# A change to a kernel

A Trainium2 kernel in raw Bass. Each change is traced through the code before it is run; then its result is given, and at the end why.

## The inputs

From the reference program:

~~~python
kernel_name = 'mk_dlrm_tower_d1_rec_r8_f6bb90'
~~~

The reference program's inputs, by name, type and shape:

~~~text
r_dense_output: float32 [2048, 128]
ids: int32 [2048, 26]
tbl_0: float32 [1000, 128]
tbl_1: float32 [12500, 128]
tbl_2: float32 [1000, 128]
tbl_3: float32 [125000, 128]
tbl_4: float32 [1250, 128]
tbl_5: float32 [1000, 128]
tbl_6: float32 [1000, 128]
tbl_7: float32 [12500, 128]
tbl_8: float32 [1000, 128]
tbl_9: float32 [1000, 128]
tbl_10: float32 [1250, 128]
tbl_11: float32 [12500, 128]
tbl_12: float32 [1000, 128]
tbl_13: float32 [12500, 128]
tbl_14: float32 [1000, 128]
tbl_15: float32 [1250, 128]
tbl_16: float32 [1000, 128]
tbl_17: float32 [1000, 128]
tbl_18: float32 [1250, 128]
tbl_19: float32 [1000, 128]
tbl_20: float32 [1000, 128]
tbl_21: float32 [1000, 128]
tbl_22: float32 [12500, 128]
tbl_23: float32 [1000, 128]
tbl_24: float32 [1250, 128]
tbl_25: float32 [1000, 128]
W_top1: float32 [607, 512]
b_top1: float32 [512]
W_top2: float32 [512, 256]
b_top2: float32 [256]
W_top3: float32 [256, 1]
~~~

## The kernel

This version passes the check below.

~~~python
import concourse.bass as bass
from concourse import mybir
from contextlib import ExitStack
TILE, TILES, QUADS = 128, 2, 4
ONE_HOT = 8
def dlrm_tower_kernel(nc, dense, ids, ids_hot, tables, tables_hot, w_top1, b_top1, w_top2, b_top2, w_top3, out):
    fp32 = mybir.dt.float32
    fp32r = mybir.dt.float32r
    i32 = mybir.dt.int32
    ALU = mybir.AluOpType
    ACT = mybir.ActivationFunctionType
    P = 128
    D = dense.shape[1]
    B = dense.shape[0]
    NX = len(tables_hot)
    NGV = len(tables) + 1
    F = NGV + NX
    J, Q = QUADS, 32
    N = P * TILES
    R = TILES * Q
    U = B // N
    GROUPS = [range(g, min(g + 4, NGV)) for g in range(0, NGV, 4)]
    NG = len(GROUPS)
    QB = 16
    NP = F * (F - 1) // 2
    ZC = 3
    ZP = NP // ZC
    OFF = [f * (F - 1) - f * (f - 1) // 2 for f in range(F)]
    H1, H2 = w_top1.shape[1], w_top2.shape[1]
    M1, M2 = H1 // P, H2 // P
    V = tables_hot[0].shape[0]
    VC = 8
    VP = V // VC
    T_STEPS = [(0, 1), (2, 3), (4,)]
    ORDER = [("V", 0), ("O", 0), ("V", 1), ("O", 1), ("V", 2), ("G", (0, 0)), ("Z", 0), ("O", 2), ("G", (0, 1)),
             ("T", (1, 0)), ("L1", 0), ("T", (1, 1)), ("O", 3), ("T", (1, 2)), ("L1", 1), ("O", 4), ("D", 0),
             ("G", (1, 0)), ("L2", 0), ("O", 5), ("L2", 1), ("T", (0, 0)), ("O", 6), ("T", (0, 1)), ("G", (1, 1)),
             ("O", 7), ("L3", 0), ("T", (0, 2))]
    T_FIRST = [3, 5, 6]
    assert NX % 2 == 0 and NX == 8 and TILES * NG % 2 == 0 and NP % ZC == 0 and V == VC * VP
    assert M1 == 4 and M2 == 2 and U * N == B and U > 3
    VB = 3
    VF = [range(f, min(f + 2 * VB, F - 1)) for f in range(0, F - 1, 2 * VB)]
    assert F % 2 == 1
    V_STEPS = [(0, 1), (2, 3), (4,)]
    Z0 = len(VF)
    Z_BATCHES = [(0, 1), (2,)]
    L10 = Z0 + 2
    L11, L20 = L10 + 1, L10 + 2
    L30 = L20 + 2
    NB = L30 + 1
    assert NB % 2 == 0 and Z0 == 5
    ctx = ExitStack()
    with ctx:
        def sb_(name, shape, dt=fp32):
            return ctx.enter_context(nc.sbuf_tensor(name, shape, dt))
        def sem(name):
            return ctx.enter_context(nc.semaphore(name))
        idx = [sb_(f"idx{s}", [P, NGV - 1], i32) for s in range(2)]
        emb = [sb_(f"emb{s}", [P, NGV, D]) for s in range(2)]
        embT = sb_("embT", [P, TILES, P * F + 32 - F])
        hotT = sb_("hotT", [P, NX, N])
        idx_hot = sb_("idx_hot", [P, NX, N], i32)
        row_i = sb_("row_i", [P, VC], i32)
        row = sb_("row", [P, VC])
        hot = [sb_(f"hot{s}", [VP, VC, N], fp32r) for s in range(2)]
        tab_hi = sb_("tab_hi", [VP, NX, VC, D], fp32r)
        tab_lo = sb_("tab_lo", [VP, NX, VC, D], fp32r)
        denseT = sb_("denseT", [P, J, R])
        dense_hi = sb_("dense_hi", [P, N], fp32r)
        dense_lo = sb_("dense_lo", [P, N], fp32r)
        gram = sb_("gram", [P, F, R])
        pairs = sb_("pairs", [R, J, NP])
        pairs_hi = sb_("pairs_hi", [ZP, ZC, N], fp32r)
        pairs_lo = sb_("pairs_lo", [ZP, ZC, N], fp32r)
        h1 = sb_("h1", [P, M1, N])
        stage = [h1[:, :, :].rearrange("p m n -> p (m n)"), gram[:, :, :].rearrange("p f r -> p (f r)")[:, 0:M1 * N]]
        assert VC * D <= M1 * N <= F * R
        h1_hi = sb_("h1_hi", [P, M1, N], fp32r)
        h1_lo = sb_("h1_lo", [P, M1, N], fp32r)
        h2 = sb_("h2", [P, M2, N])
        y = sb_("y", [1, N])
        wz_hi = sb_("wz_hi", [ZP, ZC, H1], fp32r)
        wz_lo = sb_("wz_lo", [ZP, ZC, H1], fp32r)
        wd = sb_("wd", [P, H1])
        wd_hi = sb_("wd_hi", [P, H1], fp32r)
        wd_lo = sb_("wd_lo", [P, H1], fp32r)
        w2_hi = sb_("w2_hi", [P, M1, H2], fp32r)
        w2_lo = sb_("w2_lo", [P, M1, H2], fp32r)
        w3 = sb_("w3", [P, M2])
        b1 = sb_("b1", [P, M1])
        b2 = sb_("b2", [P, M2])
        ident = sb_("ident", [P, P])
        def bank(name):
            return ctx.enter_context(nc.psum_tensor(name, [P, 512], fp32))
        tp = [bank(f"tp{i}") for i in range(2)]
        op = bank("op")
        ip = bank("ip")
        gp = [bank(f"gp{i}") for i in range(2)]
        wp = [bank(f"wp{i}") for i in range(2)]
        s_ident = sem("s_ident")
        s_zero = sem("s_zero")
        s_pad = sem("s_pad")
        s_rowi = sem("s_rowi")
        s_row = sem("s_row")
        s_stage = [sem(f"s_stage{s}") for s in range(2)]
        s_hi = sem("s_hi")
        s_lo = sem("s_lo")
        s_wd = sem("s_wd")
        s_small = sem("s_small")
        s_idx = [sem(f"s_idx{s}") for s in range(2)]
        s_dense = [sem(f"s_dense{s}") for s in range(2)]
        s_emb = [[sem(f"s_emb{s}_{g}") for g in range(NG)] for s in range(2)]
        s_idx_hot = sem("s_idx_hot")
        ip_full = sem("ip_full")
        hot_made = sem("hot_made")
        op_full = sem("op_full")
        op_free = sem("op_free")
        hot_moved = sem("hot_moved")
        tp_full = [sem(f"tp_full{b}") for b in range(2)]
        tp_free = [sem(f"tp_free{b}") for b in range(2)]
        gp_full = [sem(f"gp_full{b}") for b in range(2)]
        gp_free = [sem(f"gp_free{b}") for b in range(2)]
        wp_full = [sem(f"wp_full{b}") for b in range(2)]
        wp_free = [sem(f"wp_free{b}") for b in range(2)]
        dense_hi_done = sem("dense_hi_done")
        h1_half = sem("h1_half")
        dense_cut = sem("dense_cut")
        pairs_cut = sem("pairs_cut")
        h1_cut = sem("h1_cut")
        h1_done = sem("h1_done")
        s_out = sem("s_out")
        TU = TILES * NG // 2
        GU = TILES
        WU = NB // 2
        def wait(eng, semaphore, value):
            if not isinstance(value, int) or value > 0:
                eng.wait_ge(semaphore, value)
        def units(eng, unit):
            unit(0)
            with eng.Fori(1, U - 2) as u:
                unit(u)
            unit(U - 2)
            unit(U - 1)
        def before(u, a):
            return not isinstance(u, int) or 0 <= u + a < U
        def alone(u):
            return isinstance(u, int) and u == U - 1
        STAGED = NX + 4
        W_STEPS = {("V", 0): NX, ("Z", 0): NX + 1, ("L1", 0): NX + 2, ("L1", 1): NX + 3}
        def staged_in(k):
            return (k % 2, 16 * (k // 2 + 1)) if k < NX else (0, 16 * (NX // 2 + k - NX + (2 if k == NX + 3 else 1)))
        block = ctx.enter_context(nc.Block())
        @block.sync
        def _(sp):
            def load_tile(u, t):
                at = u * N + t * P
                sp.dma_start(idx[t][:, :], ids[bass.ds(at, P), :]).then_inc(s_idx[t], 16)
                sp.dma_start(emb[t][:, 0, :], dense[bass.ds(at, P), :]).then_inc(s_dense[t], 16)
            def load_idx_hot(v):
                sp.dma_start(idx_hot[:, :, :], ids_hot[bass.ds(v, 1), :].to_broadcast([P, NX * N])
                             .rearrange("p (x n) -> p x n", n=N)).then_inc(s_idx_hot, 16)
            def load_stage(k):
                s, _ = staged_in(k)
                if k < NX:
                    if k >= 2:
                        sp.wait_ge(s_lo, k - 1)
                    sp.dma_start(stage[s][0:VP, :], tables_hot[k].rearrange("(p c) d -> p (c d)", c=VC)).then_inc(s_stage[s], 16)
                    return
                sp.wait_ge(s_lo, k)
                if k == NX:
                    sp.dma_start(stage[s][0:ZP, :], w_top1[D:D + 2 * ZP, :].rearrange("(c p) n -> p c n", p=ZP)
                                 ).then_inc(s_stage[s], 16)
                elif k == NX + 1:
                    sp.dma_start(stage[s][0:ZP, 0:H1], w_top1[D + 2 * ZP:D + NP, :]).then_inc(s_stage[s], 16)
                elif k == NX + 2:
                    sp.dma_start(stage[s][:, :], w_top2.rearrange("(k p) n -> p k n", p=P)).then_inc(s_stage[s], 16)
                else:
                    sp.dma_start(stage[s][:, 0:H1], w_top1[0:D, :]).then_inc(s_stage[s], 16)
                    sp.dma_start(stage[s][:, H1:2 * H1], w_top1[D + NP:, :]).then_inc(s_stage[s], 16)
            load_tile(0, 0)
            load_idx_hot(0)
            load_tile(0, 1)
            for k in range(NX):
                load_stage(k)
            sp.dma_start(w3[:, :], w_top3).then_inc(s_small, 16)
            sp.dma_start(b1[:, :], b_top1).then_inc(s_small, 16)
            sp.dma_start(b2[:, :], b_top2).then_inc(s_small, 16)
            sp.wait_ge(hot_made, NX)
            load_idx_hot(1)
            load_stage(NX)
            def unit(u):
                if before(u, 1):
                    for t in range(TILES):
                        n = (t + 1) * NG - 1
                        sp.wait_ge(tp_full[n % 2], u * TU + n // 2 + 1)
                        load_tile(u + 1, t)
                        if not before(u, -1) and t == 0:
                            for k in range(NX + 1, STAGED):
                                load_stage(k)
                if before(u, 2):
                    sp.wait_ge(ip_full, (u + 1) * NX // 2)
                    load_idx_hot(u + 2)
            units(sp, unit)
        @block.gpsimd
        def _(pool):
            nc.gpsimd.memset(ident[:, :], 0.0).then_inc(s_zero, 1)
            nc.gpsimd.iota(row_i[:, :], [[1, VC]], base=0, channel_multiplier=VC).then_inc(s_rowi, 1)
            nc.gpsimd.memset(embT[:, :, P * F:], 0.0).then_inc(s_pad, 1)
            pool.wait_ge(s_zero, 1)
            nc.gpsimd.affine_select(out=ident[:, :], in_=ident[:, :], compare_op=ALU.not_equal, fill=1.0,
                                    base=0, pattern=[[-1, P]], channel_multiplier=1).then_inc(s_ident, 1)
            pool.wait_ge(s_rowi, 1)
            nc.gpsimd.tensor_copy(row[:, :], row_i[:, :]).then_inc(s_row, 1)
            turned = [pool.alloc_register(f"turned{b}") for b in range(2)]
            for b in range(2):
                pool.reg_mov(turned[b], 1)
            def unit(u):
                for t in range(TILES):
                    pool.wait_ge(s_idx[t], u * 16 + 16)
                    for g, vectors in enumerate(GROUPS):
                        b = (t * NG + g) % 2
                        if isinstance(u, int):
                            wait(pool, tp_full[b], (u - 1) * TU + (t * NG + g) // 2 + 1 if u else 0)
                        else:
                            pool.wait_ge(tp_full[b], turned[b])
                            pool.reg_add(turned[b], turned[b], 1)
                        for f in vectors:
                            if f:
                                nc.gpsimd.indirect_dma_start(
                                    emb[t][:, f, :], None, tables[f - 1],
                                    bass.IndirectOffsetOnAxis(ap=idx[t][:, f - 1:f], axis=0),
                                ).then_inc(s_emb[t][g], 16)
            units(pool, unit)
        def part(k):
            s = stage[staged_in(k)[0]]
            if k < NX:
                return s[0:VP, :], tab_hi[:, k, :, :], tab_lo[:, k, :, :]
            if k == NX:
                return s[0:ZP, :], wz_hi[:, 0:2, :], wz_lo[:, 0:2, :]
            if k == NX + 1:
                return s[0:ZP, 0:H1], wz_hi[:, 2, :], wz_lo[:, 2, :]
            if k == NX + 2:
                return s[:, :], w2_hi[:, :, :], w2_lo[:, :, :]
            return wd[:, :], wd_hi[:, :], wd_lo[:, :]
        def flat(ap):
            return ap if len(ap.shape) == 2 else ap.rearrange("p a b -> p (a b)")
        def embT_of(f, n, t):
            return embT[:, t, 0:P * F].rearrange("p (b f) -> p f b", f=F)[:, f:f + n, :]
        def copy_pairs(copy, b, vectors):
            for i, f in enumerate(vectors):
                lot = slice(i % 2 * R, i % 2 * R + R)
                last = copy(pairs[:, :, OFF[f]:OFF[f] + F - 1 - f],
                            wp[b][lot, i // 2 * P:(i // 2 + 1) * P].rearrange("p (j f) -> p j f", f=32)[:, :, f + 1:F])
            return last
        @block.vector
        def _(dve):
            def make_hot(v, k):
                n = v * NX + k
                wait(dve, op_full, n - 1)
                if isinstance(v, int) and v == 0:
                    for c in range(VC):
                        last = nc.vector.tensor_scalar(hot[k % 2][:, c, :], idx_hot[0:VP, k, :], row[0:VP, c:c + 1],
                                                       None, ALU.is_equal)
                    last.then_inc(hot_made, 1)
                    return
                if k % 2 == 0:
                    dve.wait_ge(ip_full, (v - 1) * NX // 2 + k // 2 + 1)
                indices = ip[0:VP, k % 2 * N:(k % 2 + 1) * N]
                nc.vector.tensor_tensor(hot[k % 2][:, :, :], indices.unsqueeze(1).broadcast_to([VP, VC, N]),
                                        row[0:VP, :].unsqueeze(2).broadcast_to([VP, VC, N]),
                                        ALU.is_equal).then_inc(hot_made, 1)
            def cut(k):
                src, hi, lo = part(k)
                if k == STAGED - 1:
                    place, come = staged_in(k)
                    dve.wait_ge(s_stage[place], come)
                    s = stage[place]
                    nc.vector.tensor_tensor(wd[:, :], s[:, 0:H1], s[:, H1:2 * H1], ALU.add).then_inc(s_wd, 1)
                dve.wait_ge(s_hi, k + 1)
                nc.vector.tensor_tensor(flat(lo), flat(src), flat(hi).bitcast(fp32), ALU.subtract).then_inc(s_lo, 1)
            dve.wait_ge(s_row, 1)
            dve.wait_ge(s_idx_hot, 16)
            for k in range(NX):
                make_hot(0, k)
                cut(k)
            make_hot(1, 0)
            make_hot(1, 1)
            def unit(u):
                dve.wait_ge(op_free, (u + 1) * NX)
                if before(u, -1):
                    dve.wait_ge(gp_full[1], u * GU)
                for t in range(TILES):
                    nc.vector.tensor_copy(embT_of(NGV, NX, t), hotT[:, :, t * P:(t + 1) * P]).then_inc(hot_moved, 1)
                for step, a in ORDER:
                    if step == "D":
                        if before(u, -1):
                            dve.wait_ge(wp_full[L11 % 2], (u - 1) * WU + L11 // 2 + 1)
                        cut_dense(u)
                    elif step == "O" and before(u, 1):
                        if a + 2 < NX:
                            make_hot(u + 1, a + 2)
                        elif before(u, 2):
                            make_hot(u + 2, a + 2 - NX)
                    elif before(u, -1):
                        tower(u - 1, step, a)
                    elif (step, a) in W_STEPS:
                        cut(W_STEPS[step, a])
            def cut_dense(u):
                for b in range(2):
                    dve.wait_ge(tp_free[b], (u + 1) * TU)
                src = denseT[:, :, :].rearrange("p j r -> p (j r)")
                nc.vector.tensor_copy(dense_hi[:, :], src).then_inc(dense_hi_done, 1)
                dve.wait_ge(dense_hi_done, u + 1)
                nc.vector.tensor_tensor(dense_lo[:, :], src, dense_hi[:, :].bitcast(fp32), ALU.subtract).then_inc(dense_cut, 1)
            def tower(u, step, a):
                if step == "V":
                    for i in V_STEPS[a]:
                        if alone(u) and i % 2 == 0:
                            dve.wait_ge(wp_full[0], u * WU + i // 2 + 1)
                            copy_pairs(nc.vector.tensor_copy, 0, VF[i]).then_inc(wp_free[0], 1)
                elif step == "Z":
                    for i, chunks in enumerate(Z_BATCHES):
                        b = (Z0 + i) % 2
                        cs = slice(chunks[0], chunks[-1] + 1)
                        dve.wait_ge(pairs_cut, u * 2 + i + 1)
                        nc.vector.tensor_tensor(flat(pairs_lo[:, cs, :]), wp[b][0:ZP, 0:len(chunks) * N],
                                                flat(pairs_hi[:, cs, :]).bitcast(fp32),
                                                ALU.subtract).then_inc(wp_free[b], 1)
                elif step == "L1":
                    dve.wait_ge(h1_cut, u * 2 + a + 1)
                    half = slice(2 * a, 2 * a + 2)
                    nc.vector.tensor_tensor(flat(h1_lo[:, half, :]), flat(h1[:, half, :]),
                                            flat(h1_hi[:, half, :]).bitcast(fp32), ALU.subtract).then_inc(h1_done, 1)
            units(dve, unit)
            for step, a in ORDER:
                if step in ("V", "Z", "L1"):
                    tower(U - 1, step, a)
        @block.scalar
        def _(act):
            def copy(dst, src):
                return nc.scalar.activation(dst, src, ACT.Copy)
            def indices(v, k):
                n = v * NX + k
                act.wait_ge(hot_made, n)
                if k == 0:
                    act.wait_ge(s_idx_hot, v * 16 + 16)
                copy(ip[0:VP, :], flat(idx_hot[0:VP, k:k + 2, :])).then_inc(ip_full, 1)
            def cut(k):
                src, hi, _ = part(k)
                if k < STAGED - 1:
                    place, come = staged_in(k)
                    act.wait_ge(s_stage[place], come)
                else:
                    act.wait_ge(s_wd, 1)
                copy(flat(hi), src).then_inc(s_hi, 1)
            def looked_up(v, k):
                n = v * NX + k
                act.wait_ge(op_full, n + 1)
                copy(hotT[:, k, :], op[:, 0:N]).then_inc(op_free, 1)
            def turned(u, t, part):
                for g in T_STEPS[part]:
                    vectors = GROUPS[g]
                    n = t * NG + g
                    b = n % 2
                    act.wait_ge(tp_full[b], u * TU + n // 2 + 1)
                    if g == 0:
                        if t == 0:
                            wait(act, dense_cut, u)
                        copy(denseT[:, :, t * Q:(t + 1) * Q],
                             tp[b][:, 0:P].rearrange("p (j q) -> p j q", q=Q))
                    copy(embT_of(vectors[0], len(vectors), t),
                         tp[b][:, 0:len(vectors) * P].rearrange("p (f b) -> p f b", b=P)
                         ).then_inc(tp_free[b], 1)
            for k in range(NX):
                cut(k)
                if k:
                    looked_up(0, k - 1)
                if k - 1 in T_FIRST:
                    turned(0, 0, T_FIRST.index(k - 1))
            looked_up(0, NX - 1)
            indices(1, 0)
            act.wait_ge(s_small, 48)
            def unit(u):
                for step, a in ORDER:
                    if step == "O" and a == 0:
                        act.wait_ge(hot_moved, (u + 1) * TILES)
                    if step == "T":
                        t, part = a
                        if t == 1:
                            turned(u, t, part)
                        elif before(u, 1):
                            turned(u + 1, t, part)
                    elif step == "G":
                        t, b = a
                        act.wait_ge(gp_full[b], u * GU + t + 1)
                        at = t * Q + b * QB
                        copy(gram[:, :, at:at + QB].rearrange("p f r -> p r f"),
                             gp[b][:, 0:QB * F].rearrange("p (q f) -> p q f", f=F)).then_inc(gp_free[b], 1)
                    elif step == "O":
                        if before(u, 1):
                            looked_up(u + 1, a)
                            if a % 2 == 0:
                                if a + 2 < NX:
                                    indices(u + 1, a + 2)
                                elif before(u, 2):
                                    indices(u + 2, 0)
                    elif before(u, -1):
                        tower(u - 1, step, a)
                    elif (step, a) in W_STEPS:
                        cut(W_STEPS[step, a])
            def tower(u, step, a):
                if step == "V":
                    for i in V_STEPS[a]:
                        b = i % 2
                        if b == 1 or not alone(u):
                            act.wait_ge(wp_full[b], u * WU + i // 2 + 1)
                            copy_pairs(copy, b, VF[i]).then_inc(wp_free[b], 1)
                elif step == "Z":
                    for i, chunks in enumerate(Z_BATCHES):
                        n = Z0 + i
                        act.wait_ge(wp_full[n % 2], u * WU + n // 2 + 1)
                        copy(flat(pairs_hi[:, chunks[0]:chunks[-1] + 1, :]),
                             wp[n % 2][0:ZP, 0:len(chunks) * N]).then_inc(pairs_cut, 1)
                elif step == "L1":
                    n = L10 + a
                    act.wait_ge(wp_full[n % 2], u * WU + n // 2 + 1)
                    for i in range(2):
                        m = 2 * a + i
                        last = nc.scalar.activation(h1[:, m, :], wp[n % 2][:, i * N:(i + 1) * N], ACT.Relu, bias=b1[:, m:m + 1])
                        last.then_inc([h1_half, wp_free[n % 2]][i], 1)
                    act.wait_ge(h1_half, u * 2 + a + 1)
                    act.wait_ge(wp_free[n % 2], u * WU + n // 2 + 1)
                    half = slice(2 * a, 2 * a + 2)
                    copy(flat(h1_hi[:, half, :]), flat(h1[:, half, :])).then_inc(h1_cut, 1)
                elif step == "L2":
                    n = L20 + a
                    act.wait_ge(wp_full[n % 2], u * WU + n // 2 + 1)
                    nc.scalar.activation(h2[:, a, :], wp[n % 2][:, 0:N], ACT.Relu, bias=b2[:, a:a + 1]).then_inc(wp_free[n % 2], 1)
                elif step == "L3":
                    n = L30
                    act.wait_ge(wp_full[n % 2], u * WU + n // 2 + 1)
                    wait(act, s_out, u * 16)
                    copy(y[:, :], wp[n % 2][0:1, 0:N]).then_inc(wp_free[n % 2], 1)
                    act.wait_ge(wp_free[n % 2], u * WU + n // 2 + 1)
                    act.dma_start(out[bass.ds(u * N, N), :].rearrange("n o -> o n"), y[:, :]).then_inc(s_out, 16)
            act.wait_ge(s_lo, NX)
            units(act, unit)
            for step, a in ORDER:
                if step in ("V", "Z", "L1", "L2", "L3"):
                    tower(U - 1, step, a)
            act.wait_ge(s_out, U * 16)
        @block.tensor
        def _(pe):
            def look_up(v, k):
                n = v * NX + k
                pe.wait_ge(hot_made, n + 1)
                wait(pe, op_free, n)
                if isinstance(v, int) and v == 0:
                    pe.wait_ge(s_lo, k + 1)
                for c in range(VC):
                    for part_of in (tab_hi, tab_lo):
                        last = nc.tensor.matmul(op[:, 0:N], part_of[:, k, c, :], hot[k % 2][:, c, :],
                                                start=(c == 0 and part_of is tab_hi),
                                                stop=(c == VC - 1 and part_of is tab_lo))
                last.then_inc(op_full, 1)
            def products(o, terms):
                all_ = [m for w_hi, w_lo, x_hi, x_lo in terms for m in ((w_hi, x_hi), (w_hi, x_lo), (w_lo, x_hi))]
                for i, (w, x) in enumerate(all_):
                    last = nc.tensor.matmul(o, w, x, start=(i == 0), stop=(i == len(all_) - 1))
                return last
            def turn(u, t, part):
                for g in T_STEPS[part]:
                    vectors = GROUPS[g]
                    n = t * NG + g
                    b = n % 2
                    if g == 0:
                        pe.wait_ge(s_dense[t], u * 16 + 16)
                    rows = 16 * len([f for f in vectors if f])
                    pe.wait_ge(s_emb[t][g], u * rows + rows)
                    wait(pe, tp_free[b], u * TU + n // 2)
                    for i, f in enumerate(vectors):
                        last = nc.tensor.transpose(tp[b][:, i * P:(i + 1) * P], emb[t][:, f, :], ident[:, :])
                    last.then_inc(tp_full[b], 1)
            pe.wait_ge(s_ident, 1)
            pe.wait_ge(s_pad, 1)
            for k in range(NX):
                look_up(0, k)
                if k in T_FIRST:
                    turn(0, 0, T_FIRST.index(k))
            def unit(u):
                for step, a in ORDER:
                    if step == "T":
                        t, part = a
                        if t == 1:
                            turn(u, t, part)
                        elif before(u, 1):
                            turn(u + 1, t, part)
                    elif step == "G":
                        t, b = a
                        if b == 0:
                            for i in range(2):
                                pe.wait_ge(tp_free[i], u * TU + ((t + 1) * NG + 1 - i) // 2)
                            pe.wait_ge(hot_moved, u * TILES + t + 1)
                        wait(pe, gp_free[b], u * GU + t)
                        for j in range(J):
                            for q in range(QB):
                                at = (j * Q + b * QB + q) * F
                                last = nc.tensor.matmul(gp[b][32 * j:32 * j + 32, q * F:(q + 1) * F],
                                                        embT[:, t, at:at + 32], embT[:, t, at:at + F],
                                                        start=True, stop=True)
                        last.then_inc(gp_full[b], 1)
                    elif step == "O":
                        if before(u, 1):
                            look_up(u + 1, a)
                    elif before(u, -1):
                        tower(u - 1, step, a)
            turned = pe.alloc_register("turned")
            pe.reg_mov(turned, (Z0 + 1) // 2)
            def tower(u, step, a):
                if step == "V":
                    if a == 0:
                        for b in range(2):
                            pe.wait_ge(gp_free[b], (u + 1) * GU)
                    for i in V_STEPS[a]:
                        b = i % 2
                        wait(pe, wp_free[b], u * WU + i // 2)
                        for k, f in enumerate(VF[i][::2]):
                            last = nc.tensor.transpose(wp[b][:, k * P:(k + 1) * P],
                                                       gram[:, f:f + 2, :].rearrange("p f r -> p (f r)"), ident[:, :])
                        last.then_inc(wp_full[b], 1)
                elif step == "Z":
                    pe.wait_ge(wp_free[1], u * WU + Z0 // 2)
                    if isinstance(u, int):
                        pe.wait_ge(wp_free[0], u * WU + (Z0 + 1) // 2)
                    else:
                        pe.wait_ge(wp_free[0], turned)
                        pe.reg_add(turned, turned, WU)
                    for i, chunks in enumerate(Z_BATCHES):
                        b = (Z0 + i) % 2
                        for k, c in enumerate(chunks):
                            for j in range(J):
                                last = nc.tensor.transpose(wp[b][0:ZP, k * N + j * R:k * N + (j + 1) * R],
                                                           pairs[:, j, c * ZP:(c + 1) * ZP], ident[0:R, 0:R])
                        last.then_inc(wp_full[b], 1)
                elif step == "L1":
                    n = L10 + a
                    if a == 0:
                        pe.wait_ge(s_lo, STAGED)
                        for b in range(2):
                            pe.wait_ge(wp_free[b], u * WU + (L10 + 1 - b) // 2)
                        pe.wait_ge(dense_cut, u + 1)
                    wait(pe, wp_free[n % 2], u * WU + n // 2)
                    for i in range(2):
                        cols = slice((2 * a + i) * P, (2 * a + i + 1) * P)
                        last = products(wp[n % 2][:, i * N:(i + 1) * N],
                                        [(wd_hi[:, cols], wd_lo[:, cols], dense_hi[:, :], dense_lo[:, :])]
                                        + [(wz_hi[:, c, cols], wz_lo[:, c, cols], pairs_hi[:, c, :], pairs_lo[:, c, :])
                                           for c in range(ZC)])
                    last.then_inc(wp_full[n % 2], 1)
                elif step == "L2":
                    n = L20 + a
                    pe.wait_ge(h1_done, u * 2 + 2)
                    wait(pe, wp_free[n % 2], u * WU + n // 2)
                    cols = slice(a * P, (a + 1) * P)
                    products(wp[n % 2][:, 0:N], [(w2_hi[:, k, cols], w2_lo[:, k, cols], h1_hi[:, k, :], h1_lo[:, k, :])
                                                 for k in range(M1)]).then_inc(wp_full[n % 2], 1)
                elif step == "L3":
                    n = L30
                    for b in range(2):
                        pe.wait_ge(wp_free[b], u * WU + (L30 + 1 - b) // 2)
                    for k in range(M2):
                        last = nc.tensor.matmul(wp[n % 2][0:1, 0:N], w3[:, k:k + 1], h2[:, k, :],
                                                start=(k == 0), stop=(k == M2 - 1))
                    last.then_inc(wp_full[n % 2], 1)
            units(pe, unit)
            for step, a in ORDER:
                if step in ("V", "Z", "L1", "L2", "L3"):
                    tower(U - 1, step, a)
def in_tiles(a):
    q = TILE // QUADS
    a = a.reshape(a.shape[0] // (TILE * TILES), QUADS, TILES, q, a.shape[1])
    return a.transpose(0, 2, 1, 3, 4).reshape(-1, a.shape[4])
def kernel(**inputs):
    import numpy as np
    import concourse.bacc as bacc
    from concourse.bass_utils import run_bass_kernel_spmd
    nc = bacc.Bacc("TRN2", target_bir_lowering=False, num_devices=1)
    arrays = {}
    def feed(name, a):
        a = np.ascontiguousarray(a)
        arrays[f"in_{name}"] = a
        return nc.dram_tensor(f"in_{name}", a.shape, mybir.dt.from_np(a.dtype), kind="ExternalInput").ap()
    n_tables = inputs["ids"].shape[1]
    by_size = sorted(range(n_tables), key=lambda i: inputs[f"tbl_{i}"].shape[0])
    one_hot = sorted(by_size[:ONE_HOT])
    gathered = [i for i in range(n_tables) if i not in one_hot]
    order = [0] + [i + 1 for i in gathered + one_hot]
    n_vectors, width = n_tables + 1, inputs["r_dense_output"].shape[1]
    row_of, row = {}, width
    for f in range(n_vectors):
        for g in range(f + 1, n_vectors):
            row_of[f, g] = row
            row += 1
    pair_rows = [row_of[min(order[a], order[b]), max(order[a], order[b])]
                 for a in range(n_vectors) for b in range(a + 1, n_vectors)]
    w_top1 = np.asarray(inputs["W_top1"])
    w_top1 = w_top1[list(range(width)) + pair_rows + list(range(row, w_top1.shape[0]))]
    ids_rows = in_tiles(np.asarray(inputs["ids"]))
    unit = TILE * TILES
    ids_hot = ids_rows[:, one_hot].reshape(-1, unit, ONE_HOT).transpose(0, 2, 1).reshape(-1, ONE_HOT * unit)
    by_partition = [np.asarray(inputs[n]).reshape(-1, TILE).T for n in ("b_top1", "b_top2", "W_top3")]
    dense = feed("dense", in_tiles(np.asarray(inputs["r_dense_output"])))
    ids = feed("ids", ids_rows[:, gathered])
    hot = feed("ids_hot", ids_hot)
    tables = [feed(f"tbl_{i}", np.asarray(inputs[f"tbl_{i}"])) for i in gathered]
    tables_hot = [feed(f"tbl_{i}", np.asarray(inputs[f"tbl_{i}"])) for i in one_hot]
    w1 = feed("W_top1", w_top1)
    w2 = feed("W_top2", np.asarray(inputs["W_top2"]))
    b1, b2, w3 = (feed(n, a) for n, a in zip(("b_top1", "b_top2", "W_top3"), by_partition))
    out = nc.dram_tensor("out_y", (dense.shape[0], 1), mybir.dt.float32, kind="ExternalOutput").ap()
    dlrm_tower_kernel(nc, dense, ids, hot, tables, tables_hot, w1, b1, w2, b2, w3, out)
    r = run_bass_kernel_spmd(nc, [arrays], core_ids=[0])
    return r.results[0]["out_y"]
~~~

## The check

Each version is built for the chip and then run in the instruction-level simulator with its race detector on. The run must end, and the outputs must be finite and agree with the reference within bounds. A version can fail by a data race, a semaphore race, a deadlock, NaN or inf, wrong values, a read of memory that it has not written, or a refusal by the build. The simulator fills memory that was never written with NaN and refuses most reads of bytes that still belong to an earlier tile.

## Change 1, to the kernel above

~~~diff
--- before.py
+++ after.py
@@ -36,6 +36,11 @@
              ("T", (1, 0)), ("L1", 0), ("T", (1, 1)), ("O", 3), ("T", (1, 2)), ("L1", 1), ("O", 4), ("D", 0),
              ("G", (1, 0)), ("L2", 0), ("O", 5), ("L2", 1), ("T", (0, 0)), ("O", 6), ("T", (0, 1)), ("G", (1, 1)),
              ("O", 7), ("L3", 0), ("T", (0, 2))]
+    FIRST = [("O", 0), ("G", (0, 0)), ("W", 0), ("G", (0, 1)), ("T", (1, 0)), ("O", 1), ("T", (1, 1)), ("O", 2), ("W", 1),
+             ("O", 3), ("T", (1, 2)), ("G", (1, 0)), ("W", 2), ("O", 4), ("D", 0), ("W", 3), ("G", (1, 1)), ("O", 5),
+             ("T", (0, 0)), ("O", 6), ("T", (0, 1)), ("O", 7), ("T", (0, 2))]
+    LAST = [("V", 0), ("T", (1, 0)), ("V", 1), ("V", 2), ("G", (0, 0)), ("Z", 0), ("G", (0, 1)), ("L1", 0), ("L1", 1),
+            ("D", 0), ("T", (1, 1)), ("L2", 0), ("L2", 1), ("T", (1, 2)), ("G", (1, 0)), ("L3", 0), ("G", (1, 1))]
     T_FIRST = [3, 5, 6]
     assert NX % 2 == 0 and NX == 8 and TILES * NG % 2 == 0 and NP % ZC == 0 and V == VC * VP
     assert M1 == 4 and M2 == 2 and U * N == B and U > 3
@@ -49,7 +54,11 @@
     L11, L20 = L10 + 1, L10 + 2
     L30 = L20 + 2
     NB = L30 + 1
+    LAST_V = [range(0, 6), range(6, 12), range(12, 18), range(18, F - 1)]
+    LAST_SHARE = [(0, 2), (1, 3)]
     assert NB % 2 == 0 and Z0 == 5
+    LAST_Z_AFTER = [(1, 0), (1, 1), (2, 2)]
+    assert OFF[LAST_V[1][0]] >= ZP and OFF[LAST_V[2][0]] >= 2 * ZP
     ctx = ExitStack()
     with ctx:
         def sb_(name, shape, dt=fp32):
@@ -111,7 +120,7 @@
         s_idx = [sem(f"s_idx{s}") for s in range(2)]
         s_dense = [sem(f"s_dense{s}") for s in range(2)]
         s_emb = [[sem(f"s_emb{s}_{g}") for g in range(NG)] for s in range(2)]
-        s_idx_hot = sem("s_idx_hot")
+        s_idx_hot = [sem(f"s_idx_hot{i}") for i in range(NX // 2)]
         ip_full = sem("ip_full")
         hot_made = sem("hot_made")
         op_full = sem("op_full")
@@ -130,6 +139,21 @@
         h1_cut = sem("h1_cut")
         h1_done = sem("h1_done")
         s_out = sem("s_out")
+        v_full = sem("v_full")
+        v_act = sem("v_act")
+        v_dve = sem("v_dve")
+        z_full = sem("z_full")
+        z_hi = sem("z_hi")
+        z_lo = sem("z_lo")
+        l1_full = sem("l1_full")
+        l1_raw = sem("l1_raw")
+        l1_hi = sem("l1_hi")
+        l1_lo = sem("l1_lo")
+        l2_full = sem("l2_full")
+        h2_act = sem("h2_act")
+        h2_dve = sem("h2_dve")
+        l3_full = sem("l3_full")
+        y_done = sem("y_done")
         TU = TILES * NG // 2
         GU = TILES
         WU = NB // 2
@@ -144,10 +168,9 @@
             unit(U - 1)
         def before(u, a):
             return not isinstance(u, int) or 0 <= u + a < U
-        def alone(u):
-            return isinstance(u, int) and u == U - 1
+        def steps(u):
+            return FIRST if not before(u, -1) else ORDER if before(u, 1) else LAST
         STAGED = NX + 4
-        W_STEPS = {("V", 0): NX, ("Z", 0): NX + 1, ("L1", 0): NX + 2, ("L1", 1): NX + 3}
         def staged_in(k):
             return (k % 2, 16 * (k // 2 + 1)) if k < NX else (0, 16 * (NX // 2 + k - NX + (2 if k == NX + 3 else 1)))
         block = ctx.enter_context(nc.Block())
@@ -157,9 +180,10 @@
                 at = u * N + t * P
                 sp.dma_start(idx[t][:, :], ids[bass.ds(at, P), :]).then_inc(s_idx[t], 16)
                 sp.dma_start(emb[t][:, 0, :], dense[bass.ds(at, P), :]).then_inc(s_dense[t], 16)
-            def load_idx_hot(v):
-                sp.dma_start(idx_hot[:, :, :], ids_hot[bass.ds(v, 1), :].to_broadcast([P, NX * N])
-                             .rearrange("p (x n) -> p x n", n=N)).then_inc(s_idx_hot, 16)
+            def load_idx_hot(v, i):
+                sp.dma_start(idx_hot[:, 2 * i:2 * i + 2, :],
+                             ids_hot[bass.ds(v, 1), 2 * i * N:2 * (i + 1) * N].to_broadcast([P, 2 * N])
+                             .rearrange("p (x n) -> p x n", n=N)).then_inc(s_idx_hot[i], 16)
             def load_stage(k):
                 s, _ = staged_in(k)
                 if k < NX:
@@ -179,28 +203,38 @@
                     sp.dma_start(stage[s][:, 0:H1], w_top1[0:D, :]).then_inc(s_stage[s], 16)
                     sp.dma_start(stage[s][:, H1:2 * H1], w_top1[D + NP:, :]).then_inc(s_stage[s], 16)
             load_tile(0, 0)
-            load_idx_hot(0)
+            load_idx_hot(0, 0)
+            load_stage(0)
+            load_stage(1)
+            load_idx_hot(0, 1)
             load_tile(0, 1)
-            for k in range(NX):
+            for i in range(2, NX // 2):
+                load_idx_hot(0, i)
+            for k in range(2, NX):
                 load_stage(k)
+                if k % 2:
+                    i = k // 2 - 1
+                    sp.wait_ge(hot_made, 2 * i + 2)
+                    load_idx_hot(1, i)
             sp.dma_start(w3[:, :], w_top3).then_inc(s_small, 16)
             sp.dma_start(b1[:, :], b_top1).then_inc(s_small, 16)
             sp.dma_start(b2[:, :], b_top2).then_inc(s_small, 16)
+            load_stage(NX)
             sp.wait_ge(hot_made, NX)
-            load_idx_hot(1)
-            load_stage(NX)
+            load_idx_hot(1, NX // 2 - 1)
             def unit(u):
                 if before(u, 1):
                     for t in range(TILES):
                         n = (t + 1) * NG - 1
                         sp.wait_ge(tp_full[n % 2], u * TU + n // 2 + 1)
                         load_tile(u + 1, t)
-                        if not before(u, -1) and t == 0:
-                            for k in range(NX + 1, STAGED):
+                        if before(u, 2):
+                            for i in (2 * t, 2 * t + 1):
+                                sp.wait_ge(ip_full, u * NX // 2 + i + 1)
+                                load_idx_hot(u + 2, i)
+                        if not before(u, -1):
+                            for k in (NX + 1, NX + 2) if t == 0 else (NX + 3,):
                                 load_stage(k)
-                if before(u, 2):
-                    sp.wait_ge(ip_full, (u + 1) * NX // 2)
-                    load_idx_hot(u + 2)
             units(sp, unit)
         @block.gpsimd
         def _(pool):
@@ -247,11 +281,13 @@
             return ap if len(ap.shape) == 2 else ap.rearrange("p a b -> p (a b)")
         def embT_of(f, n, t):
             return embT[:, t, 0:P * F].rearrange("p (b f) -> p f b", f=F)[:, f:f + n, :]
-        def copy_pairs(copy, b, vectors):
+        V_BANKS, Z_BANKS = [tp[0], tp[1], op, ip], [wp[0], tp[0], tp[1]]
+        L1_BANKS, L2_BANKS, L3_BANK = [gp[0], gp[1], wp[1], op], [wp[0], ip], tp[0]
+        def copy_pairs(copy, src, vectors):
             for i, f in enumerate(vectors):
                 lot = slice(i % 2 * R, i % 2 * R + R)
                 last = copy(pairs[:, :, OFF[f]:OFF[f] + F - 1 - f],
-                            wp[b][lot, i // 2 * P:(i // 2 + 1) * P].rearrange("p (j f) -> p j f", f=32)[:, :, f + 1:F])
+                            src[lot, i // 2 * P:(i // 2 + 1) * P].rearrange("p (j f) -> p j f", f=32)[:, :, f + 1:F])
             return last
         @block.vector
         def _(dve):
@@ -259,6 +295,7 @@
                 n = v * NX + k
                 wait(dve, op_full, n - 1)
                 if isinstance(v, int) and v == 0:
+                    dve.wait_ge(s_idx_hot[k // 2], 16)
                     for c in range(VC):
                         last = nc.vector.tensor_scalar(hot[k % 2][:, c, :], idx_hot[0:VP, k, :], row[0:VP, c:c + 1],
                                                        None, ALU.is_equal)
@@ -280,19 +317,21 @@
                 dve.wait_ge(s_hi, k + 1)
                 nc.vector.tensor_tensor(flat(lo), flat(src), flat(hi).bitcast(fp32), ALU.subtract).then_inc(s_lo, 1)
             dve.wait_ge(s_row, 1)
-            dve.wait_ge(s_idx_hot, 16)
+            make_hot(0, 0)
             for k in range(NX):
-                make_hot(0, k)
+                if k + 1 < NX:
+                    make_hot(0, k + 1)
                 cut(k)
             make_hot(1, 0)
-            make_hot(1, 1)
             def unit(u):
                 dve.wait_ge(op_free, (u + 1) * NX)
                 if before(u, -1):
                     dve.wait_ge(gp_full[1], u * GU)
                 for t in range(TILES):
                     nc.vector.tensor_copy(embT_of(NGV, NX, t), hotT[:, :, t * P:(t + 1) * P]).then_inc(hot_moved, 1)
-                for step, a in ORDER:
+                if not before(u, -1):
+                    make_hot(1, 1)
+                for step, a in steps(u):
                     if step == "D":
                         if before(u, -1):
                             dve.wait_ge(wp_full[L11 % 2], (u - 1) * WU + L11 // 2 + 1)
@@ -304,22 +343,16 @@
                             make_hot(u + 2, a + 2 - NX)
                     elif before(u, -1):
                         tower(u - 1, step, a)
-                    elif (step, a) in W_STEPS:
-                        cut(W_STEPS[step, a])
+                    elif step == "W":
+                        cut(NX + a)
             def cut_dense(u):
-                for b in range(2):
-                    dve.wait_ge(tp_free[b], (u + 1) * TU)
+                dve.wait_ge(tp_free[NG % 2], u * TU + NG // 2 + 1)
                 src = denseT[:, :, :].rearrange("p j r -> p (j r)")
                 nc.vector.tensor_copy(dense_hi[:, :], src).then_inc(dense_hi_done, 1)
                 dve.wait_ge(dense_hi_done, u + 1)
                 nc.vector.tensor_tensor(dense_lo[:, :], src, dense_hi[:, :].bitcast(fp32), ALU.subtract).then_inc(dense_cut, 1)
             def tower(u, step, a):
-                if step == "V":
-                    for i in V_STEPS[a]:
-                        if alone(u) and i % 2 == 0:
-                            dve.wait_ge(wp_full[0], u * WU + i // 2 + 1)
-                            copy_pairs(nc.vector.tensor_copy, 0, VF[i]).then_inc(wp_free[0], 1)
-                elif step == "Z":
+                if step == "Z":
                     for i, chunks in enumerate(Z_BATCHES):
                         b = (Z0 + i) % 2
                         cs = slice(chunks[0], chunks[-1] + 1)
@@ -332,19 +365,33 @@
                     half = slice(2 * a, 2 * a + 2)
                     nc.vector.tensor_tensor(flat(h1_lo[:, half, :]), flat(h1[:, half, :]),
                                             flat(h1_hi[:, half, :]).bitcast(fp32), ALU.subtract).then_inc(h1_done, 1)
+            def last_tower():
+                for i in LAST_SHARE[1]:
+                    dve.wait_ge(v_full, i + 1)
+                    copy_pairs(nc.vector.tensor_copy, V_BANKS[i], LAST_V[i]).then_inc(v_dve, 1)
+                for c in range(ZC):
+                    dve.wait_ge(z_hi, c + 1)
+                    nc.vector.tensor_tensor(pairs_lo[:, c, :], Z_BANKS[c][0:ZP, 0:N], pairs_hi[:, c, :].bitcast(fp32),
+                                            ALU.subtract).then_inc(z_lo, 1)
+                for m in range(M1):
+                    dve.wait_ge(l1_raw, m + 1)
+                    nc.vector.tensor_copy(h1_hi[:, m, :], h1[:, m, :]).then_inc(l1_hi, 1)
+                    dve.wait_ge(l1_hi, m + 1)
+                    nc.vector.tensor_tensor(h1_lo[:, m, :], h1[:, m, :], h1_hi[:, m, :].bitcast(fp32),
+                                            ALU.subtract).then_inc(l1_lo, 1)
+                dve.wait_ge(l2_full, 2)
+                nc.vector.tensor_scalar(h2[:, 1, :], L2_BANKS[1][:, 0:N], b2[:, 1:2], 0.0, ALU.add, ALU.max).then_inc(h2_dve, 1)
             units(dve, unit)
-            for step, a in ORDER:
-                if step in ("V", "Z", "L1"):
-                    tower(U - 1, step, a)
+            last_tower()
         @block.scalar
         def _(act):
             def copy(dst, src):
                 return nc.scalar.activation(dst, src, ACT.Copy)
             def indices(v, k):
                 n = v * NX + k
-                act.wait_ge(hot_made, n)
-                if k == 0:
-                    act.wait_ge(s_idx_hot, v * 16 + 16)
+                if not (isinstance(v, int) and n == NX):
+                    act.wait_ge(hot_made, n)
+                act.wait_ge(s_idx_hot[k // 2], v * 16 + 16)
                 copy(ip[0:VP, :], flat(idx_hot[0:VP, k:k + 2, :])).then_inc(ip_full, 1)
             def cut(k):
                 src, hi, _ = part(k)
@@ -378,11 +425,12 @@
                     looked_up(0, k - 1)
                 if k - 1 in T_FIRST:
                     turned(0, 0, T_FIRST.index(k - 1))
+                if k == NX - 2:
+                    indices(1, 0)
             looked_up(0, NX - 1)
-            indices(1, 0)
             act.wait_ge(s_small, 48)
             def unit(u):
-                for step, a in ORDER:
+                for step, a in steps(u):
                     if step == "O" and a == 0:
                         act.wait_ge(hot_moved, (u + 1) * TILES)
                     if step == "T":
@@ -407,15 +455,14 @@
                                     indices(u + 2, 0)
                     elif before(u, -1):
                         tower(u - 1, step, a)
-                    elif (step, a) in W_STEPS:
-                        cut(W_STEPS[step, a])
+                    elif step == "W":
+                        cut(NX + a)
             def tower(u, step, a):
                 if step == "V":
                     for i in V_STEPS[a]:
                         b = i % 2
-                        if b == 1 or not alone(u):
-                            act.wait_ge(wp_full[b], u * WU + i // 2 + 1)
-                            copy_pairs(copy, b, VF[i]).then_inc(wp_free[b], 1)
+                        act.wait_ge(wp_full[b], u * WU + i // 2 + 1)
+                        copy_pairs(copy, wp[b], VF[i]).then_inc(wp_free[b], 1)
                 elif step == "Z":
                     for i, chunks in enumerate(Z_BATCHES):
                         n = Z0 + i
@@ -444,11 +491,27 @@
                     copy(y[:, :], wp[n % 2][0:1, 0:N]).then_inc(wp_free[n % 2], 1)
                     act.wait_ge(wp_free[n % 2], u * WU + n // 2 + 1)
                     act.dma_start(out[bass.ds(u * N, N), :].rearrange("n o -> o n"), y[:, :]).then_inc(s_out, 16)
+            def last_tower():
+                for i in LAST_SHARE[0]:
+                    act.wait_ge(v_full, i + 1)
+                    copy_pairs(copy, V_BANKS[i], LAST_V[i]).then_inc(v_act, 1)
+                for c in range(ZC):
+                    act.wait_ge(z_full, c + 1)
+                    copy(pairs_hi[:, c, :], Z_BANKS[c][0:ZP, 0:N]).then_inc(z_hi, 1)
+                for m in range(M1):
+                    act.wait_ge(l1_full, m + 1)
+                    nc.scalar.activation(h1[:, m, :], L1_BANKS[m][:, 0:N], ACT.Relu,
+                                         bias=b1[:, m:m + 1]).then_inc(l1_raw, 1)
+                act.wait_ge(l2_full, 1)
+                nc.scalar.activation(h2[:, 0, :], L2_BANKS[0][:, 0:N], ACT.Relu, bias=b2[:, 0:1]).then_inc(h2_act, 1)
+                act.wait_ge(l3_full, 1)
+                act.wait_ge(s_out, (U - 1) * 16)
+                copy(y[:, :], L3_BANK[0:1, 0:N]).then_inc(y_done, 1)
+                act.wait_ge(y_done, 1)
+                act.dma_start(out[(U - 1) * N:U * N, :].rearrange("n o -> o n"), y[:, :]).then_inc(s_out, 16)
             act.wait_ge(s_lo, NX)
             units(act, unit)
-            for step, a in ORDER:
-                if step in ("V", "Z", "L1", "L2", "L3"):
-                    tower(U - 1, step, a)
+            last_tower()
             act.wait_ge(s_out, U * 16)
         @block.tensor
         def _(pe):
@@ -489,7 +552,7 @@
                 if k in T_FIRST:
                     turn(0, 0, T_FIRST.index(k))
             def unit(u):
-                for step, a in ORDER:
+                for step, a in steps(u):
                     if step == "T":
                         t, part = a
                         if t == 1:
@@ -573,10 +636,60 @@
                         last = nc.tensor.matmul(wp[n % 2][0:1, 0:N], w3[:, k:k + 1], h2[:, k, :],
                                                 start=(k == 0), stop=(k == M2 - 1))
                     last.then_inc(wp_full[n % 2], 1)
+            def last_tower():
+                def layer_1(m, w_hi, w_lo, x_hi, x_lo, first=False, final=False):
+                    cols = slice(m * P, (m + 1) * P)
+                    o = L1_BANKS[m][:, 0:N]
+                    nc.tensor.matmul(o, w_hi[:, cols], x_hi, start=first, stop=False)
+                    nc.tensor.matmul(o, w_hi[:, cols], x_lo, start=False, stop=False)
+                    return nc.tensor.matmul(o, w_lo[:, cols], x_hi, start=False, stop=final)
+                def layer_1_dense(m):
+                    layer_1(m, wd_hi, wd_lo, dense_hi[:, :], dense_lo[:, :], first=True)
+                pe.wait_ge(dense_cut, U)
+                for b in range(2):
+                    pe.wait_ge(wp_free[b], (U - 1) * WU)
+                pe.wait_ge(gp_free[0], U * GU)
+                layer_1_dense(0)
+                layer_1_dense(2)
+                pe.wait_ge(gp_free[1], U * GU)
+                for i, vectors in enumerate(LAST_V):
+                    for k, f in enumerate(vectors[::2]):
+                        last = nc.tensor.transpose(V_BANKS[i][:, k * P:(k + 1) * P],
+                                                   gram[:, f:f + 2, :].rearrange("p f r -> p (f r)"), ident[:, :])
+                    last.then_inc(v_full, 1)
+                layer_1_dense(1)
+                for c in range(ZC):
+                    by_act, by_dve = LAST_Z_AFTER[c]
+                    wait(pe, v_act, by_act)
+                    wait(pe, v_dve, by_dve)
+                    for j in range(J):
+                        last = nc.tensor.transpose(Z_BANKS[c][0:ZP, j * R:(j + 1) * R],
+                                                   pairs[:, j, c * ZP:(c + 1) * ZP], ident[0:R, 0:R])
+                    last.then_inc(z_full, 1)
+                layer_1_dense(3)
+                for c in range(ZC):
+                    pe.wait_ge(z_lo, c + 1)
+                    for m in range(M1):
+                        last = layer_1(m, wz_hi[:, c, :], wz_lo[:, c, :], pairs_hi[:, c, :], pairs_lo[:, c, :],
+                                       final=c == ZC - 1)
+                        if c == ZC - 1:
+                            last.then_inc(l1_full, 1)
+                for k in range(M1):
+                    pe.wait_ge(l1_lo, k + 1)
+                    for a in range(M2):
+                        cols = slice(a * P, (a + 1) * P)
+                        nc.tensor.matmul(L2_BANKS[a][:, 0:N], w2_hi[:, k, cols], h1_hi[:, k, :], start=(k == 0), stop=False)
+                        nc.tensor.matmul(L2_BANKS[a][:, 0:N], w2_hi[:, k, cols], h1_lo[:, k, :], start=False, stop=False)
+                        last = nc.tensor.matmul(L2_BANKS[a][:, 0:N], w2_lo[:, k, cols], h1_hi[:, k, :], start=False,
+                                                stop=(k == M1 - 1))
+                        if k == M1 - 1:
+                            last.then_inc(l2_full, 1)
+                pe.wait_ge(h2_act, 1)
+                nc.tensor.matmul(L3_BANK[0:1, 0:N], w3[:, 0:1], h2[:, 0, :], start=True, stop=False)
+                pe.wait_ge(h2_dve, 1)
+                nc.tensor.matmul(L3_BANK[0:1, 0:N], w3[:, 1:2], h2[:, 1, :], start=False, stop=True).then_inc(l3_full, 1)
             units(pe, unit)
-            for step, a in ORDER:
-                if step in ("V", "Z", "L1", "L2", "L3"):
-                    tower(U - 1, step, a)
+            last_tower()
 def in_tiles(a):
     q = TILE // QUADS
     a = a.reshape(a.shape[0] // (TILE * TILES), QUADS, TILES, q, a.shape[1])
~~~

### Trace

1. Hunks in order.
- `FIRST`, `LAST`: new step orders for units 0 and U-1.
- `LAST_V`, `LAST_SHARE`, `LAST_Z_AFTER`, one assert on `OFF`.
- `s_idx_hot` becomes four semaphores; 15 new semaphores `v_full` to `y_done`.
- `steps(u)` replaces `alone` and `W_STEPS`.
- SP: `idx_hot` loaded in four slices; prologue and `load_stage` reordered.
- `V_BANKS`, `Z_BANKS`, `L1_BANKS`, `L2_BANKS`, `L3_BANK` reuse `tp`, `op`, `ip`, `gp`, `wp`; `copy_pairs` takes a source.
- DVE: `make_hot` one ahead of `cut`, `make_hot(1, 1)` moved, one `tp_free` wait in `cut_dense`, `last_tower`.
- ACT: `indices` waits changed, `indices(1, 0)` moved to k=6, `last_tower`.
- PE: `steps(u)`, `last_tower`.

2. Constants. `T_STEPS` gives NG=5, TU=5. Z0=5 with F odd leaves F=27 (NP=351, ZP=117) or neighbours; F=25 gives four VF ranges, F=29 gives NP=406, not divisible by 3, F=31 gives NGV=23 and NG=6. So F=27, NGV=19, R=64, N=256, WU=5+2+2+2+1=12 halved, 6. `OFF[6]`=156-15=141≥117, `OFF[12]`=312-66=246≥234: the assert holds. Each semaphore total stays far under 256.

3. Prologue, deadlock? SP loads `idx_hot(0,0..3)` before any wait. At k=3, i=0: `sp.wait_ge(hot_made, 2)`; DVE issues `make_hot(0,0)`, `make_hot(0,1)` with no positive `op_full` wait, so this is met. `load_stage(k)` waits `s_lo ≥ k-1`; `cut(k-2)` on DVE sits behind `make_hot(0,k-1)`, which waits `op_full ≥ k-2`, look_up(0,k-3), needing `s_lo ≥ k-2`: earlier, no cycle. k=7, i=2 waits `hot_made ≥ 6`. `hot[k%2]` overwrite: `make_hot(0,k+1)` waits `op_full ≥ k`, look_up(k-1) done, the last reader of that slot.

4. `indices(1, 0)` at k=6 with no `hot_made` wait. It waits `s_idx_hot[0] ≥ 32`, the load issued at SP k=3, before stage 4. `ip` has no earlier reader, since unit 0 `make_hot` reads `idx_hot`. Each `s_idx_hot[i]` second load is issued after `hot_made ≥ 2i+2`, which follows the first load's 16, so no ambiguous count. `load_idx_hot(1,3)` waits `hot_made ≥ 8`. `make_hot(1,0)` waits `op_full ≥ 7`, `ip_full ≥ 1`. `make_hot(1,1)` waits `op_full ≥ 8`; it follows `make_hot(1,0)` on DVE, which saw `ip_full`.

5. SP unit u: `ip_full ≥ 4u+i+1` before `load_idx_hot(u+2, i)`. `indices(v, 2i)` is increment (v-1)·4+i+1; for v=u+1 that is 4u+i+1, the last reader of slice i. Cycle in unit 0? t=0: i=0,1 need `indices(1,0)` and `indices(1,2)` (ACT O0, before W0, needs `hot_made ≥ 10`, `s_idx_hot[1] ≥ 32`, both early). Then stage 9 waits `s_lo ≥ 9` (W0), stage 10 waits `s_lo ≥ 10` (W1 on both engines). W1 in FIRST follows O2, T(1,1): those need tile 1 of unit 0, loaded in the prologue, and `indices(1,4)` needs `s_idx_hot[2] ≥ 32`, issued at k=7. t=1: `tp_full[1] ≥ 5` needs T(1,2) after O3; DVE reaches O1 (`make_hot(1,3)`) before W1. i=3 needs `indices(1,6)` at ACT O4, after W2 (stage 10, already issued). Then stage 11 waits `s_lo ≥ 11`. ACT W3 waits `s_wd`, after it; O6 `indices(2,0)` needs `s_idx_hot[0] ≥ 48`, issued at t=0. No cycle.

6. `stage[1]` aliases `gram`; last use k=7, `cut(7)`. ACT waits `s_lo ≥ NX` before its units, unchanged, so G writes are ordered. `stage[0]` aliases `h1`; ACT's first `h1` write follows PE `s_lo ≥ STAGED`.

7. `cut_dense`: `tp_free[1] ≥ 5u+3`. t=1, g=0 is n=5, bank 1; bank 1 holds n=1,3,5,7,9, so n=5 is increment 3 of the unit. That increment rides the `embT` copy after the `denseT` copy on ACT. The old waits also relied on later ACT increments for this copy; the Trainium skill, page "PSUM — Partial Sum Buffer", gives ScalarE a strict FIFO queue. The t=0 half was written earlier still. In FIRST, G(1,0) waits `tp_free[0] ≥ 5`, `tp_free[1] ≥ 5`, T(1,2) precedes it.

8. LAST for u=U-1. No O steps: ACT's `hot_moved` wait goes, and so does `looked_up`, so `hotT` is not rewritten. D follows L1,1 and waits `wp_full[0]` (L11=8) ≥ (U-2)·6+5, L1,1 done. T(1,0) needs `emb[1]` of unit U-1: loaded in SP unit U-2, gathered after `tp_full` of unit U-2. The t=1 `embT` writes by ACT at T(1,0) against G(1,1) reads of unit U-2: ACT waited `gp_full[1]` in its own G(1,1) step. `gram` overwrite at G(0,0): ACT has waited `wp_full` for all V steps first. `wp` order V,Z,L1,L2,L3 is kept. `denseT` t=1 write has `dense_cut ≥ U-1` seen at t=0.

9. PE `last_tower` first writes. `wp_free[b] ≥ (U-1)·6` frees both `wp`; `gp_free[0] ≥ 2U` frees `gp[0]`, `gp_free[1]` frees `gp[1]` and `gram`. `tp[0]`, `tp[1]`: G(1,0) waited both ≥ 5U. `op`: last ACT read is `op_free` U·8; DVE waited it, then `hot_moved`, which PE waited. `ip`: last read `make_hot(U-1,7)`, PE waited `hot_made ≥ 8U`. `LAST_V[3]` = 18..25 uses four transposes, 512 columns, f+2 ≤ 26.

10. V copies. ACT reads `tp[0]`, `op`; DVE reads `tp[1]`, `ip`: separate banks, disjoint `pairs` columns. Prior `pairs` readers (Z of U-2) precede `v_full` on PE.
Z c=0 writes `wp[0]`, reads columns 0..117, inside V0 (0..141): `v_act ≥ 1`. c=1 writes `tp[0]` (V0 read done), columns 117..234 inside V0, V1 (to 246): (1,1). c=2 writes `tp[1]`, needs all: (2,2). `layer_1_dense(3)` writes `op` after `v_act ≥ 2`. ACT then DVE read each Z bank in order through `z_hi`. `pairs_hi`, `pairs_lo` earlier readers are PE L1 matmuls and, for `pairs_hi`, the DVE subtraction of the Z step, which PE waited for through `wp_free`; all before `z_full`.

11. Accumulation. L1 groups live in four distinct banks `gp[0]`, `gp[1]`, `wp[1]`, `op`, each opened with `start=True`; no transpose lands in them afterwards (`op` transposes come before `layer_1_dense(3)`). `l1_full` rises per m at c=2; ACT reads bank m while PE writes bank m+1. L2 writes `wp[0]` (Z0, DVE read done by `z_lo`) and `ip` (`v_dve ≥ 2`). L3 writes `tp[0]`, freed by `z_lo ≥ 2`.

12. `h1` writes by ACT against DVE's reads for U-2: PE waited `h1_done` in L2, then `l1_full`. `h1_hi` is now written by DVE `tensor_copy` into fp32r, the form used for `dense_hi`, with `l1_hi` guarding the same-engine read. `h2[:,1]` by DVE: one PSUM input, pointer scalar `b2`, add then max, equal to Relu with bias. `b2` ordering: ACT waited `s_small`, DVE later waited ACT increments (`z_hi`). `h2` earlier readers, L3 of U-2, precede `l2_full`. `y` waits `s_out ≥ (U-1)·16`; final wait U·16 counts U stores.

13. Weighing. No cycle, miscount or shared live bank was found. The riskiest new access is the DVE read of `denseT` behind `dve.wait_ge(tp_free[NG % 2], u * TU + NG // 2 + 1)`, ordered by an increment on the next ACT instruction; second is the reuse of `op` and `ip`, closed by the `hot_moved` and `hot_made` chains. The version is expected to pass, with a data race the residual risk.

Verdict before the run: it passes the check (chance of passing: 72 in 100).

### Result

The version passed the check.

## Why change 1 passed

A near version failed with a data race:

~~~text
PsumBankConflict: PSUM bank conflict (core 0): Activation READ(gp0) and the earlier DVE READ(gp0) both use PSUM bank 4, partitions 0-31, and nothing orders them: the earlier instruction is DVE instruction #211 and engine Activation is only synchronized with DVE instructions through #210.
[cut]
~~~

From that version to this one:

~~~diff
--- before.py
+++ after.py
@@ -147,6 +147,6 @@
         z_lo = sem("z_lo")
         l1_full = sem("l1_full")
+        l1_raw = sem("l1_raw")
         l1_hi = sem("l1_hi")
-        l1_raw = sem("l1_raw")
         l1_lo = sem("l1_lo")
         l2_full = sem("l2_full")
@@ -375,8 +375,6 @@
                                             ALU.subtract).then_inc(z_lo, 1)
                 for m in range(M1):
-                    dve.wait_ge(l1_full, m + 1)
-                    nc.vector.tensor_scalar(h1[:, m, :], L1_BANKS[m][:, 0:N], b1[:, m:m + 1], 0.0,
-                                            ALU.add, ALU.max).then_inc(l1_raw, 1)
                     dve.wait_ge(l1_raw, m + 1)
+                    nc.vector.tensor_copy(h1_hi[:, m, :], h1[:, m, :]).then_inc(l1_hi, 1)
                     dve.wait_ge(l1_hi, m + 1)
                     nc.vector.tensor_tensor(h1_lo[:, m, :], h1[:, m, :], h1_hi[:, m, :].bitcast(fp32),
@@ -503,6 +501,6 @@
                 for m in range(M1):
                     act.wait_ge(l1_full, m + 1)
-                    nc.scalar.activation(h1_hi[:, m, :], L1_BANKS[m][:, 0:N], ACT.Relu,
-                                         bias=b1[:, m:m + 1]).then_inc(l1_hi, 1)
+                    nc.scalar.activation(h1[:, m, :], L1_BANKS[m][:, 0:N], ACT.Relu,
+                                         bias=b1[:, m:m + 1]).then_inc(l1_raw, 1)
                 act.wait_ge(l2_full, 1)
                 nc.scalar.activation(h2[:, 0, :], L2_BANKS[0][:, 0:N], ACT.Relu, bias=b2[:, 0:1]).then_inc(h2_act, 1)
~~~

The tightest place is the layer 1 evacuation in `last_tower`, where ACT and DVE both need the contents of `L1_BANKS[m]`. In the near version both engines waited on `l1_full, m + 1` and then read the bank. DVE read it with `tensor_scalar(h1[:, m, :], L1_BANKS[m][:, 0:N], ...)` and ACT with the `activation` into `h1_hi`. No semaphore ran between the two reads.

`L1_BANKS[0]` is `gp[0]`, the fifth bank allocated, which matches "gp0" and "PSUM bank 4" in the message. That `tensor_scalar` at m=0 was the only DVE read of `gp[0]` in the near version, so it is the read that the message names as instruction #211.

The rule comes from the Trainium skill, page "PSUM — Partial Sum Buffer": two engines must not access one bank × quadrant at once, and a read against a read counts. The message applies the same rule.

In the passing version only ACT reads `L1_BANKS[m]`. It writes `h1` and raises `l1_raw`. After `dve.wait_ge(l1_raw, m + 1)`, DVE builds `h1_hi` and `h1_lo` from SBUF, with `l1_hi` between its two instructions.

The `Z_BANKS` are still read by both engines, and `dve.wait_ge(z_hi, c + 1)` puts DVE after ACT. The `V_BANKS` and `L2_BANKS` are split by bank. A chip run was not run.

The trace in hindsight. Steps 10 to 12 decided it. They gave each reused bank one reader or an ordered pair, including ACT alone on `L1_BANKS`.

Step 2 is false in "Each semaphore total stays far under 256". `s_emb[t][1]` gains 64 per unit and `U > 3`, so it reaches at least 256. The 256 limit counts semaphores, and the kernel declares 68.

Step 13 ranked the `denseT` read as riskiest and did not name the L1 banks, where the near version broke. The result settles, for the simulator, the `tp_free[NG % 2]` wait and the reuse of `op` and `ip`. Step 7 took completion order from a page that states FIFO queues. On a chip that was not run.

To carry over. When a change shares the evacuation of PSUM between ACT and DVE, list the readers of each bank. Two engines that wait on the same PE semaphore are not ordered against each other by it, so where both access one bank × quadrant, let one wait on the other's increment or read an SBUF copy instead.
